# A change to a kernel

A Trainium2 kernel in raw Bass. Each change is traced through the code before it is run; then its result is given, and at the end why.

## The inputs

The reference program's inputs, by name, type and shape:

~~~text
dense_ctx: float32 [1024, 16]
ids: int32 [1024, 32]
tbl_0: float32 [125000, 64]
tbl_1: float32 [1000, 64]
tbl_2: float32 [125000, 64]
tbl_3: float32 [12500, 64]
tbl_4: float32 [125000, 64]
tbl_5: float32 [12500, 64]
tbl_6: float32 [1250, 64]
tbl_7: float32 [1000, 64]
tbl_8: float32 [12500, 64]
tbl_9: float32 [1000, 64]
tbl_10: float32 [12500, 64]
tbl_11: float32 [1000, 64]
tbl_12: float32 [12500, 64]
tbl_13: float32 [1250, 64]
tbl_14: float32 [1250, 64]
tbl_15: float32 [12500, 64]
tbl_16: float32 [12500, 64]
tbl_17: float32 [1000, 64]
tbl_18: float32 [12500, 64]
tbl_19: float32 [1250, 64]
tbl_20: float32 [1250, 64]
tbl_21: float32 [1000, 64]
tbl_22: float32 [1250, 64]
tbl_23: float32 [1250, 64]
tbl_24: float32 [1250, 64]
tbl_25: float32 [1250, 64]
tbl_26: float32 [1000, 64]
tbl_27: float32 [1000, 64]
tbl_28: float32 [1000, 64]
tbl_29: float32 [1000, 64]
tbl_30: float32 [1000, 64]
tbl_31: float32 [1000, 64]
W_top1: float32 [512, 512]
b_top1: float32 [512]
W_top2: float32 [512, 256]
b_top2: float32 [256]
W_top3: float32 [256, 1]
L0_rec_W: float32 [496, 64, 64]
~~~

## The kernel

This version passes the check below.

~~~python
import concourse.bass as bass
from concourse import mybir
from contextlib import ExitStack
FP32 = mybir.dt.float32
INT32 = mybir.dt.int32
ALU = mybir.AluOpType
ACT = mybir.ActivationFunctionType
FP32R = mybir.dt.float32r
BATCH, FIELDS, DIM, DENSE = 1024, 32, 64, 16
PAIRS = FIELDS * (FIELDS - 1) // 2
HID1, HID2 = 512, 256
PART = 128
HALF = 512
HALVES = BATCH // HALF
TILES = BATCH // PART
LEVELS = FIELDS // 2
KT = 4
O1, O2 = HID1 // PART, HID2 // PART
TURNS = [[(i, m) for m in range((i + 1) // 2, LEVELS)] for i in reversed(range(FIELDS))]
FIRST = [sum(len(t) for t in TURNS[:n]) for n in range(FIELDS + 1)]
BLOCKS = [b for t in TURNS for b in t]
NB = len(BLOCKS)
GROUP = 4
GROUPS = NB // GROUP
GROUPS_PER_KT = GROUPS // KT
CHUNK = 4
LAG = 2
AHEAD = 4
LRING, PRING, ROWRING, XRING, RAWRING = 3, 5, 5, 3, 3
def pair_row(i, j):
    return i * (2 * FIELDS - i - 1) // 2 + j - i - 1
def chunks(n):
    return (len(TURNS[n]) + CHUNK - 1) // CHUNK
CHUNKS_BEFORE = [sum(chunks(k) for k in range(n)) for n in range(FIELDS + 1)]
def prepares_after(n, k):
    return n + 1 < FIELDS and k == max(0, len(TURNS[n]) - AHEAD)
def ring_uses():
    u, of_field, of_block = 2, [0, 1], []
    for n, turn in enumerate(TURNS):
        for k in range(len(turn)):
            of_block.append(u)
            u += 1
            if prepares_after(n, k) and n + 1 > 1:
                of_field.append(u)
                u += 1
    return of_field, of_block, u
FIELD_USE, BLOCK_USE, TOP_USE = ring_uses()
USER = {**{u: ("field", n) for n, u in enumerate(FIELD_USE)}, **{u: ("block", b) for b, u in enumerate(BLOCK_USE)}}
def group_after(b):
    done = b - LAG
    return done // GROUP if done >= 0 and done % GROUP == GROUP - 1 else None
def groups_left():
    return [g for g in range(GROUPS) if GROUP * g + GROUP - 1 + LAG >= NB]
def place(b):
    g = b // GROUP
    return g // GROUPS_PER_KT, 32 * (b % GROUP) + 2 * (g % GROUPS_PER_KT)
def top1_runs(n):
    runs = {}
    for b in range(FIRST[n], FIRST[n + 1]):
        i, m = BLOCKS[b]
        part, at = place(b)
        for two in range(2):
            if 2 * m + two > i:
                runs.setdefault((part, b % GROUP, two), []).append((at + two, pair_row(i, 2 * m + two)))
    return [(part, *rows[0], len(rows)) for (part, _, _), rows in runs.items()]
def build(nc, dense_ctx, ids, tables, W_top1, b_top1, W_top2, b_top2, W_top3, W, y):
    ctx = ExitStack()
    with ctx:
        def sb(name, shape, dt=FP32):
            return ctx.enter_context(nc.sbuf_tensor(name, shape, dt))
        def sem(name):
            return ctx.enter_context(nc.semaphore(name))
        ids_sb = sb("ids_sb", [PART, TILES, FIELDS], INT32)
        dense_sb = sb("dense_sb", [PART, TILES, DENSE])
        rows = sb("rows", [PART, ROWRING, TILES, 2, DIM])
        xT = sb("xT", [PART, LEVELS, BATCH])
        xsplit = sb("xsplit", [PART, XRING, 2, BATCH], FP32R)
        wraw = sb("wraw", [PART, RAWRING, LEVELS * PART])
        wsplit = sb("wsplit", [PART, 2, LEVELS * PART], FP32R)
        prod = sb("prod", [PART, PRING, BATCH])
        w1 = sb("w1", [PART, KT, HID1])
        w1d = sb("w1d", [DENSE, HID1])
        w2 = sb("w2", [PART, O1, HID2])
        w3 = sb("w3", [PART, O2])
        b1 = sb("b1", [PART, O1])
        b2 = sb("b2", [PART, O2])
        zT = sb("zT", [PART, KT, BATCH])
        denseT = sb("denseT", [DENSE, BATCH])
        ident = sb("ident", [PART, PART])
        pick = sb("pick", [PART, 62])
        h1T, h2T = xT[:, 0:O1, :], xT[:, O1:O1 + O2, :]
        ysb = xT[0:1, O1 + O2, :]
        ring = ctx.enter_context(nc.psum_tensor("ring", [PART, LRING, HALVES, HALF], FP32))
        zacc = ctx.enter_context(nc.psum_tensor("zacc", [PART, HALVES, HALF], FP32))
        ids_in = sem("ids_in")
        dense_in = sem("dense_in")
        consts_in = sem("consts_in")
        w1_in = sem("w1_in")
        w1_zeroed = sem("w1_zeroed")
        pads_zeroed = sem("pads_zeroed")
        w_in = [sem(f"w_in{r}") for r in range(RAWRING)]
        w_high = sem("w_high")
        w_low = sem("w_low")
        rows_in = [sem(f"rows_in{r}") for r in range(ROWRING)]
        ident_zeroed = sem("ident_zeroed")
        ident_made = sem("ident_made")
        pick_zeroed = sem("pick_zeroed")
        pick_made = sem("pick_made")
        rows_twice = sem("rows_twice")
        x_transposed = sem("x_transposed")
        x_high = sem("x_high")
        x_low = sem("x_low")
        x_ready = sem("x_ready")
        dense_transposed = sem("dense_transposed")
        dense_ready = sem("dense_ready")
        left_ready = sem("left_ready")
        prod_ready = sem("prod_ready")
        groups_summed = sem("groups_summed")
        z_ready = sem("z_ready")
        h1_summed = sem("h1_summed")
        h1_ready = sem("h1_ready")
        h2_summed = sem("h2_summed")
        h2_ready = sem("h2_ready")
        y_summed = sem("y_summed")
        y_ready = sem("y_ready")
        y_out = sem("y_out")
        W1_DMAS = sum(len(top1_runs(n)) for n in range(FIELDS))
        block = ctx.enter_context(nc.Block())
        @block.sync
        def _(sp):
            sp.dma_start(ids_sb[:, :, :], ids.rearrange("(t p) f -> p t f", p=PART)).then_inc(ids_in, 16)
            for n in range(1, FIELDS):
                i = FIELDS - 1 - n
                at = DIM * (1 - i % 2)
                if n - RAWRING >= 1:
                    sp.wait_ge(w_low, CHUNKS_BEFORE[n - RAWRING + 1])
                for two in range(2):
                    sp.dma_start(
                        wraw[DIM * two:DIM * two + DIM, n % RAWRING, at:at + n * DIM].rearrange("d (p e) -> d p e", e=DIM),
                        W[pair_row(i, i + 1):pair_row(i, i + 1) + n, :, :].rearrange("p d e -> d p e"),
                    ).then_inc(w_in[n % RAWRING], 16)
                if n == 1:
                    sp.dma_start(dense_sb[:, :, :], dense_ctx.rearrange("(t p) k -> p t k", p=PART)).then_inc(dense_in, 16)
                    sp.wait_ge(w1_zeroed, 1)
                for part, partition, row, count in top1_runs(n):
                    sp.dma_start(w1[partition:partition + 2 * (count - 1) + 1:2, part, :],
                                 W_top1[row:row + 2 * GROUP * (count - 1) + 1:2 * GROUP, :]).then_inc(w1_in, 16)
            sp.dma_start(w1d[:, :], W_top1[PAIRS:PAIRS + DENSE, :]).then_inc(consts_in, 16)
            sp.dma_start(w2[:, :, :], W_top2.rearrange("(k p) n -> p k n", p=PART)).then_inc(consts_in, 16)
            sp.dma_start(w3[:, :], W_top3.rearrange("(k p) n -> p (k n)", p=PART),
                         allow_slow_non_contiguous=True).then_inc(consts_in, 16)
            sp.dma_start(b1[:, :], b_top1.rearrange("(k p) -> p k", p=PART),
                         allow_slow_non_contiguous=True).then_inc(consts_in, 16)
            sp.dma_start(b2[:, :], b_top2.rearrange("(k p) -> p k", p=PART),
                         allow_slow_non_contiguous=True).then_inc(consts_in, 16)
            sp.wait_ge(y_ready, 1)
            sp.dma_start(y.rearrange("b n -> n b"), ysb).then_inc(y_out, 16)
            sp.wait_ge(y_out, 16)
        @block.gpsimd
        def _(pool):
            nc.gpsimd.memset(ident[:, :], 0.0).then_inc(ident_zeroed, 1)
            pool.wait_ge(ident_zeroed, 1)
            nc.gpsimd.affine_select(out=ident[:, :], in_=ident[:, :], compare_op=ALU.not_equal, fill=1.0,
                                    base=0, pattern=[[-1, PART]], channel_multiplier=1).then_inc(ident_made, 1)
            pool.wait_ge(ids_in, 16)
            for n in range(FIELDS):
                f = FIELDS - 1 - n
                if n >= ROWRING:
                    pool.wait_ge(x_transposed, n - ROWRING + 1)
                for t in range(TILES):
                    nc.gpsimd.indirect_dma_start(
                        rows[:, n % ROWRING, t, 0, :], None, tables[f][:, :],
                        bass.IndirectOffsetOnAxis(ap=ids_sb[:, t, f:f + 1], axis=0),
                    ).then_inc(rows_in[n % ROWRING], 16)
        @block.tensor
        def _(pe):
            def wait_ring(u):
                if u < LRING:
                    return
                kind, k = USER[u - LRING]
                if kind == "block":
                    pe.wait_ge(prod_ready, k + 1)
                else:
                    pe.wait_ge(x_low, k + 1)
                    pe.wait_ge(x_ready, k + 1)
            def transpose_field(n):
                u = FIELD_USE[n]
                pe.wait_ge(rows_twice, n + 1)
                wait_ring(u)
                for t in range(TILES):
                    at = PART * (t % (TILES // HALVES))
                    last = nc.tensor.transpose(ring[:, u % LRING, t // (TILES // HALVES), at:at + PART],
                                               rows[:, n % ROWRING, t, :, :].rearrange("p a d -> p (a d)"), ident[:, :])
                last.then_inc(x_transposed, 1)
            def sum_group(g):
                part, k = g // GROUPS_PER_KT, g % GROUPS_PER_KT
                pe.wait_ge(prod_ready, GROUP * g + GROUP)
                if k == 0 and part > 0:
                    pe.wait_ge(z_ready, part)
                for h in range(HALVES):
                    for q in range(GROUP):
                        last = nc.tensor.matmul(zacc[32 * q:32 * q + 32, h, :], pick[:, 30 - 2 * k:62 - 2 * k],
                                                prod[:, (GROUP * g + q) % PRING, HALF * h:HALF * h + HALF],
                                                start=(k == 0), stop=(k == GROUPS_PER_KT - 1), skip_group_check=True)
                last.then_inc(groups_summed, 1)
            pe.wait_ge(ident_made, 1)
            pe.wait_ge(dense_in, 16)
            for t in range(TILES):
                at = PART * (t % (TILES // HALVES))
                last = nc.tensor.transpose(zacc[0:DENSE, t // (TILES // HALVES), at:at + PART], dense_sb[:, t, :], ident[:, :])
            last.then_inc(dense_transposed, 1)
            transpose_field(0)
            transpose_field(1)
            pe.wait_ge(dense_ready, 1)
            pe.wait_ge(pads_zeroed, 1)
            pe.wait_ge(pick_made, 2)
            for n, turn in enumerate(TURNS):
                if turn:
                    pe.wait_ge(x_low, n + 1)
                for k in range(len(turn)):
                    b = FIRST[n] + k
                    u = BLOCK_USE[b]
                    if k % CHUNK == 0:
                        pe.wait_ge(w_low, CHUNKS_BEFORE[n] + k // CHUNK + 1)
                    wait_ring(u)
                    for part in range(2):
                        for h in range(HALVES):
                            last = nc.tensor.matmul(ring[:, u % LRING, h, :], wsplit[:, n % 2, PART * k:PART * k + PART],
                                                    xsplit[:, n % XRING, 1 - part, HALF * h:HALF * h + HALF],
                                                    start=(part == 0), stop=(part == 1))
                    last.then_inc(left_ready, 1)
                    if prepares_after(n, k) and n + 1 > 1:
                        transpose_field(n + 1)
                    g = group_after(b)
                    if g is not None:
                        sum_group(g)
            for g in groups_left():
                sum_group(g)
            pe.wait_ge(prod_ready, NB)
            pe.wait_ge(w1_in, 16 * W1_DMAS)
            pe.wait_ge(consts_in, 16 * 5)
            for o in range(O1):
                cols = slice(PART * o, PART * o + PART)
                if o >= LRING:
                    pe.wait_ge(h1_ready, o - LRING + 1)
                for h in range(HALVES):
                    at = slice(HALF * h, HALF * h + HALF)
                    nc.tensor.matmul(ring[:, o % LRING, h, :], w1d[:, cols], denseT[:, at], start=True, stop=False)
                    for k in range(KT):
                        if o == 0 and h == 0:
                            pe.wait_ge(z_ready, k + 1)
                        last = nc.tensor.matmul(ring[:, o % LRING, h, :], w1[:, k, cols], zT[:, k, at],
                                                start=False, stop=(k == KT - 1))
                last.then_inc(h1_summed, 1)
            for o in range(O2):
                for h in range(HALVES):
                    for k in range(O1):
                        if o == 0 and h == 0:
                            pe.wait_ge(h1_ready, max(k, 1) + 1)
                        last = nc.tensor.matmul(ring[:, (O1 + o) % LRING, h, :], w2[:, k, PART * o:PART * o + PART],
                                                h1T[:, k, HALF * h:HALF * h + HALF], start=(k == 0), stop=(k == O1 - 1))
                last.then_inc(h2_summed, 1)
            for k in range(O2):
                pe.wait_ge(h2_ready, k + 1)
                for h in range(HALVES):
                    last = nc.tensor.matmul(ring[0:1, (O1 + O2) % LRING, h, :], w3[:, k:k + 1],
                                            h2T[:, k, HALF * h:HALF * h + HALF], start=(k == 0), stop=(k == O2 - 1))
            last.then_inc(y_summed, 1)
        @block.vector
        def _(dve):
            nc.vector.memset(pick[:, :], 0.0).then_inc(pick_zeroed, 1)
            nc.vector.memset(wsplit[:, 1, 0:DIM].bitcast(FP32), 0.0).then_inc(pads_zeroed, 1)
            nc.vector.memset(w1[:, :, :], 0.0).then_inc(w1_zeroed, 1)
            dve.wait_ge(pick_zeroed, 1)
            nc.vector.memset(pick[0:DIM, 30:31], 1.0).then_inc(pick_made, 1)
            nc.vector.memset(pick[DIM:PART, 31:32], 1.0).then_inc(pick_made, 1)
            def weights_low(n, c):
                dve.wait_ge(w_high, n)
                i = FIELDS - 1 - n
                first = DIM * (1 - i % 2) if c == 0 else PART * CHUNK * c
                cols = slice(first, PART * min(len(TURNS[n]), CHUNK * (c + 1)))
                nc.vector.tensor_tensor(wsplit[DIM:PART, n % 2, cols], wraw[DIM:PART, n % RAWRING, cols],
                                        wsplit[DIM:PART, n % 2, cols].bitcast(FP32), ALU.subtract).then_inc(w_low, 1)
            def field_low(n):
                dve.wait_ge(x_high, n + 1)
                dve.wait_ge(x_ready, n + 1)
                u = FIELD_USE[n]
                nc.vector.tensor_tensor(xsplit[:, n % XRING, 1, :], ring[:, u % LRING, :, :].rearrange("p h c -> p (h c)"),
                                        xsplit[:, n % XRING, 0, :].bitcast(FP32), ALU.subtract).then_inc(x_low, 1)
            weights_low(1, 0)
            field_low(0)
            field_low(1)
            for n, turn in enumerate(TURNS):
                for k, (i, m) in enumerate(turn):
                    b = FIRST[n] + k
                    u = BLOCK_USE[b]
                    dve.wait_ge(left_ready, b + 1)
                    if k == 0:
                        dve.wait_ge(x_ready, n + 1)
                    if b >= PRING:
                        dve.wait_ge(groups_summed, (b - PRING) // GROUP + 1)
                    nc.vector.tensor_tensor(prod[:, b % PRING, :], ring[:, u % LRING, :, :].rearrange("p h c -> p (h c)"),
                                            xT[:, m, :], ALU.mult).then_inc(prod_ready, 1)
                    if n + 1 < FIELDS:
                        for c in range(chunks(n + 1)):
                            if k == min(CHUNK * c, len(turn) - 1):
                                weights_low(n + 1, c)
                    if n + 1 < FIELDS and n + 1 > 1 and k == min(max(0, len(turn) - AHEAD) + 1, len(turn) - 1):
                        field_low(n + 1)
        @block.scalar
        def _(act):
            def copy_rows(n):
                act.wait_ge(rows_in[n % ROWRING], 16 * TILES * (n // ROWRING + 1))
                nc.scalar.copy(rows[:, n % ROWRING, :, 1, :], rows[:, n % ROWRING, :, 0, :]).then_inc(rows_twice, 1)
            def copy_field(n):
                u = FIELD_USE[n]
                act.wait_ge(x_transposed, n + 1)
                if n >= XRING:
                    act.wait_ge(left_ready, FIRST[n - XRING + 1])
                flat = ring[:, u % LRING, :, :].rearrange("p h c -> p (h c)")
                nc.scalar.copy(xsplit[:, n % XRING, 0, :], flat).then_inc(x_high, 1)
                f = FIELDS - 1 - n
                half = slice(DIM * (f % 2), DIM * (f % 2) + DIM)
                nc.scalar.copy(xT[half, f // 2, :], flat[half, :]).then_inc(x_ready, 1)
            def weights_high(n):
                i = FIELDS - 1 - n
                act.wait_ge(w_in[n % RAWRING], 32 * ((n - 1) // RAWRING + 1 if n % RAWRING else n // RAWRING))
                if n > 2:
                    act.wait_ge(left_ready, FIRST[n - 1])
                cols = slice(DIM * (1 - i % 2), PART * len(TURNS[n]))
                nc.scalar.copy(wsplit[:, n % 2, cols], wraw[:, n % RAWRING, cols]).then_inc(w_high, 1)
            def copy_part(g):
                part = g // GROUPS_PER_KT
                act.wait_ge(groups_summed, g + 1)
                nc.scalar.copy(zT[:, part, :], zacc[:, :, :].rearrange("p h c -> p (h c)")).then_inc(z_ready, 1)
            weights_high(1)
            act.wait_ge(dense_transposed, 1)
            nc.scalar.copy(denseT[:, :], zacc[0:DENSE, :, :].rearrange("p h c -> p (h c)")).then_inc(dense_ready, 1)
            copy_rows(0)
            copy_field(0)
            copy_rows(1)
            copy_field(1)
            for n, turn in enumerate(TURNS):
                if turn and n + 1 < FIELDS:
                    weights_high(n + 1)
                    copy_rows(n + 1)
                for k in range(len(turn)):
                    if prepares_after(n, k) and n + 1 > 1:
                        copy_field(n + 1)
                    g = group_after(FIRST[n] + k)
                    if g is not None and g % GROUPS_PER_KT == GROUPS_PER_KT - 1:
                        copy_part(g)
            copy_part(GROUPS - 1)
            act.wait_ge(consts_in, 16 * 5)
            for o in range(O1):
                act.wait_ge(h1_summed, o + 1)
                nc.scalar.activation(h1T[:, o, :], ring[:, o % LRING, :, :].rearrange("p h c -> p (h c)"), ACT.Relu,
                                     bias=b1[:, o:o + 1]).then_inc(h1_ready, 1)
            for o in range(O2):
                act.wait_ge(h2_summed, o + 1)
                nc.scalar.activation(h2T[:, o, :], ring[:, (O1 + o) % LRING, :, :].rearrange("p h c -> p (h c)"), ACT.Relu,
                                     bias=b2[:, o:o + 1]).then_inc(h2_ready, 1)
            act.wait_ge(y_summed, 1)
            nc.scalar.copy(ysb, ring[0:1, (O1 + O2) % LRING, :, :].rearrange("p h c -> p (h c)")).then_inc(y_ready, 1)
TABLES = [f"tbl_{f}" for f in range(FIELDS)]
INPUTS = ["dense_ctx", "ids", *TABLES, "W_top1", "b_top1", "W_top2", "b_top2", "W_top3", "L0_rec_W"]
def kernel(**inputs):
    import numpy as np
    import concourse.bacc as bacc
    from concourse.bass_utils import run_bass_kernel_spmd
    nc = bacc.Bacc("TRN2", target_bir_lowering=False, num_devices=1)
    arrays, aps = {}, {}
    for name in INPUTS:
        a = np.ascontiguousarray(inputs[name])
        arrays[f"in_{name}"] = a
        aps[name] = nc.dram_tensor(f"in_{name}", a.shape, mybir.dt.from_np(a.dtype), kind="ExternalInput").ap()
    y = nc.dram_tensor("out_y", (BATCH, 1), FP32, kind="ExternalOutput").ap()
    build(nc, aps["dense_ctx"], aps["ids"], [aps[t] for t in TABLES], aps["W_top1"], aps["b_top1"],
          aps["W_top2"], aps["b_top2"], aps["W_top3"], aps["L0_rec_W"], y)
    r = run_bass_kernel_spmd(nc, [arrays], core_ids=[0])
    return r.results[0]["out_y"]
~~~

## The check

Each version is built for the chip and then run in the instruction-level simulator with its race detector on. The run must end, and the outputs must be finite and agree with the reference within bounds. A version can fail by a data race, a semaphore race, a deadlock, NaN or inf, wrong values, a read of memory that it has not written, or a refusal by the build. The simulator fills memory that was never written with NaN and refuses most reads of bytes that still belong to an earlier tile.

## Change 1, to the kernel above

~~~diff
--- before.py
+++ after.py
@@ -24,31 +24,37 @@
 GROUPS = NB // GROUP
 GROUPS_PER_KT = GROUPS // KT
 CHUNK = 4
-LAG = 2
+LAG = 3
+POOL_FROM = 18
 AHEAD = 4
-LRING, PRING, ROWRING, XRING, RAWRING = 3, 5, 5, 3, 3
+LRING, PRING, ROWRING, XRING, RAWRING = 3, 8, 4, 3, 2
 def pair_row(i, j):
     return i * (2 * FIELDS - i - 1) // 2 + j - i - 1
 def chunks(n):
     return (len(TURNS[n]) + CHUNK - 1) // CHUNK
+def weights_chunk(n, c, size=CHUNK):
+    first = DIM * (n % 2) if c == 0 else PART * size * c
+    return slice(first, PART * min(len(TURNS[n]), size * (c + 1)))
 CHUNKS_BEFORE = [sum(chunks(k) for k in range(n)) for n in range(FIELDS + 1)]
-def prepares_after(n, k):
-    return n + 1 < FIELDS and k == max(0, len(TURNS[n]) - AHEAD)
+def group_after(b):
+    done = b - LAG
+    return done // GROUP if done >= 0 and done % GROUP == GROUP - 1 else None
+def prepared_after(n):
+    late = max(0, len(TURNS[n]) - AHEAD)
+    return max([k for k in range(late + 1) if group_after(FIRST[n] + k) is not None][-1:] or [late])
+PREPARED_AFTER = [None] + [prepared_after(n) for n in range(1, FIELDS - 1)] + [None]
 def ring_uses():
     u, of_field, of_block = 2, [0, 1], []
     for n, turn in enumerate(TURNS):
         for k in range(len(turn)):
             of_block.append(u)
             u += 1
-            if prepares_after(n, k) and n + 1 > 1:
+            if k == PREPARED_AFTER[n]:
                 of_field.append(u)
                 u += 1
     return of_field, of_block, u
 FIELD_USE, BLOCK_USE, TOP_USE = ring_uses()
 USER = {**{u: ("field", n) for n, u in enumerate(FIELD_USE)}, **{u: ("block", b) for b, u in enumerate(BLOCK_USE)}}
-def group_after(b):
-    done = b - LAG
-    return done // GROUP if done >= 0 and done % GROUP == GROUP - 1 else None
 def groups_left():
     return [g for g in range(GROUPS) if GROUP * g + GROUP - 1 + LAG >= NB]
 def place(b):
@@ -101,6 +107,7 @@
         w_in = [sem(f"w_in{r}") for r in range(RAWRING)]
         w_high = sem("w_high")
         w_low = sem("w_low")
+        w_low_pool = sem("w_low_pool")
         rows_in = [sem(f"rows_in{r}") for r in range(ROWRING)]
         ident_zeroed = sem("ident_zeroed")
         ident_made = sem("ident_made")
@@ -132,8 +139,11 @@
             for n in range(1, FIELDS):
                 i = FIELDS - 1 - n
                 at = DIM * (1 - i % 2)
-                if n - RAWRING >= 1:
-                    sp.wait_ge(w_low, CHUNKS_BEFORE[n - RAWRING + 1])
+                old = n - RAWRING
+                if old >= POOL_FROM:
+                    sp.wait_ge(w_low_pool, old - POOL_FROM + 1)
+                elif old >= 1:
+                    sp.wait_ge(w_low, CHUNKS_BEFORE[old + 1])
                 for two in range(2):
                     sp.dma_start(
                         wraw[DIM * two:DIM * two + DIM, n % RAWRING, at:at + n * DIM].rearrange("d (p e) -> d p e", e=DIM),
@@ -163,8 +173,18 @@
             nc.gpsimd.affine_select(out=ident[:, :], in_=ident[:, :], compare_op=ALU.not_equal, fill=1.0,
                                     base=0, pattern=[[-1, PART]], channel_multiplier=1).then_inc(ident_made, 1)
             pool.wait_ge(ids_in, 16)
+            def weights_low(n):
+                pool.wait_ge(w_high, n)
+                cols = weights_chunk(n, 0, LEVELS)
+                nc.gpsimd.tensor_tensor(wsplit[DIM:PART, n % 2, cols], wraw[DIM:PART, n % RAWRING, cols],
+                                        wsplit[DIM:PART, n % 2, cols].bitcast(FP32), ALU.subtract).then_inc(w_low_pool, 1)
+            def gathered(n):
+                pool.wait_ge(rows_in[n % ROWRING], 16 * TILES * (n // ROWRING + 1))
             for n in range(FIELDS):
                 f = FIELDS - 1 - n
+                if n - ROWRING >= POOL_FROM:
+                    gathered(n - 1)
+                    weights_low(n - ROWRING)
                 if n >= ROWRING:
                     pool.wait_ge(x_transposed, n - ROWRING + 1)
                 for t in range(TILES):
@@ -172,6 +192,9 @@
                         rows[:, n % ROWRING, t, 0, :], None, tables[f][:, :],
                         bass.IndirectOffsetOnAxis(ap=ids_sb[:, t, f:f + 1], axis=0),
                     ).then_inc(rows_in[n % ROWRING], 16)
+            gathered(FIELDS - 1)
+            for n in range(FIELDS - ROWRING, FIELDS):
+                weights_low(n)
         @block.tensor
         def _(pe):
             def wait_ring(u):
@@ -220,7 +243,9 @@
                 for k in range(len(turn)):
                     b = FIRST[n] + k
                     u = BLOCK_USE[b]
-                    if k % CHUNK == 0:
+                    if n >= POOL_FROM and k == 0:
+                        pe.wait_ge(w_low_pool, n - POOL_FROM + 1)
+                    if n < POOL_FROM and k % CHUNK == 0:
                         pe.wait_ge(w_low, CHUNKS_BEFORE[n] + k // CHUNK + 1)
                     wait_ring(u)
                     for part in range(2):
@@ -229,7 +254,7 @@
                                                     xsplit[:, n % XRING, 1 - part, HALF * h:HALF * h + HALF],
                                                     start=(part == 0), stop=(part == 1))
                     last.then_inc(left_ready, 1)
-                    if prepares_after(n, k) and n + 1 > 1:
+                    if k == PREPARED_AFTER[n]:
                         transpose_field(n + 1)
                     g = group_after(b)
                     if g is not None:
@@ -276,9 +301,7 @@
             nc.vector.memset(pick[DIM:PART, 31:32], 1.0).then_inc(pick_made, 1)
             def weights_low(n, c):
                 dve.wait_ge(w_high, n)
-                i = FIELDS - 1 - n
-                first = DIM * (1 - i % 2) if c == 0 else PART * CHUNK * c
-                cols = slice(first, PART * min(len(TURNS[n]), CHUNK * (c + 1)))
+                cols = weights_chunk(n, c)
                 nc.vector.tensor_tensor(wsplit[DIM:PART, n % 2, cols], wraw[DIM:PART, n % RAWRING, cols],
                                         wsplit[DIM:PART, n % 2, cols].bitcast(FP32), ALU.subtract).then_inc(w_low, 1)
             def field_low(n):
@@ -301,11 +324,11 @@
                         dve.wait_ge(groups_summed, (b - PRING) // GROUP + 1)
                     nc.vector.tensor_tensor(prod[:, b % PRING, :], ring[:, u % LRING, :, :].rearrange("p h c -> p (h c)"),
                                             xT[:, m, :], ALU.mult).then_inc(prod_ready, 1)
-                    if n + 1 < FIELDS:
+                    if n + 1 < POOL_FROM:
                         for c in range(chunks(n + 1)):
                             if k == min(CHUNK * c, len(turn) - 1):
                                 weights_low(n + 1, c)
-                    if n + 1 < FIELDS and n + 1 > 1 and k == min(max(0, len(turn) - AHEAD) + 1, len(turn) - 1):
+                    if k == PREPARED_AFTER[n]:
                         field_low(n + 1)
         @block.scalar
         def _(act):
@@ -324,7 +347,7 @@
                 nc.scalar.copy(xT[half, f // 2, :], flat[half, :]).then_inc(x_ready, 1)
             def weights_high(n):
                 i = FIELDS - 1 - n
-                act.wait_ge(w_in[n % RAWRING], 32 * ((n - 1) // RAWRING + 1 if n % RAWRING else n // RAWRING))
+                act.wait_ge(w_in[n % RAWRING], 32 * ((n - 1) // RAWRING + 1))
                 if n > 2:
                     act.wait_ge(left_ready, FIRST[n - 1])
                 cols = slice(DIM * (1 - i % 2), PART * len(TURNS[n]))
@@ -345,7 +368,7 @@
                     weights_high(n + 1)
                     copy_rows(n + 1)
                 for k in range(len(turn)):
-                    if prepares_after(n, k) and n + 1 > 1:
+                    if k == PREPARED_AFTER[n]:
                         copy_field(n + 1)
                     g = group_after(FIRST[n] + k)
                     if g is not None and g % GROUPS_PER_KT == GROUPS_PER_KT - 1:
~~~

### Trace

1. The hunks, in order.
- Constants: LAG 2→3, POOL_FROM=18, PRING 5→8, ROWRING 5→4, RAWRING 3→2. New `weights_chunk` and `PREPARED_AFTER`; `group_after` moves up.
- `ring_uses` takes its field points from `PREPARED_AFTER`.
- New semaphore `w_low_pool`.
- SP: the wait before reloading `wraw` splits between `w_low` and `w_low_pool`.
- Pool: `weights_low` and `gathered`, placed between gathers and after the last.
- PE: the weight wait splits at turn 18, and transposes follow `PREPARED_AFTER`.
- DVE: low weights only for turns below 18; `field_low` moves to the transpose's own k.
- ACT: new `w_in` count and new `copy_field` point.

2. Base numbers. Turn n has (n+1)//2 blocks. FIRST is 0, 1, 2, 4, 6, 9 for n=1..6, then FIRST[16]=64, [17]=72, [18]=81, [22]=121, [27]=182, [31]=240, NB=256. The name order is legal: `group_after` and FIRST stand before `prepared_after` is called, and PREPARED_AFTER has 1+30+1=32 entries, so index 31 gives None and matches no k.

3. Space. `prod` gains three slots of 4096 B = 12288. `rows` loses 8·2·64·4 = 4096. `wraw` loses 16·128·4 = 8192. The net change is 0 bytes, so the total stays that of the passing version.

4. Are all groups still summed? With LAG 3, `group_after(b)` gives g at b=4g+6: b=6→0, b=66→15, b=254→62. `groups_left` needs 4g+6>=256, so only g=63. All 64 are present and in order. `copy_part` on ACT falls at b=66, 130, 194 and at the end, the same points as the PE's.

5. Is a `prod` slot overwritten early? Block b writes slot b%8 and waits `groups_summed` for `(b - PRING) // GROUP + 1`. b=8 waits 1, and group 0 covers block 0. b=255 waits 62, and group 61 covers blocks 244..247, block 247 being the old occupant. Can it lock? Block 8 on DVE needs sum 0, issued on PE after block 6's matmul; the sum needs prod_ready 4. DVE can reach block 7 without that sum, and of the ring PE block 6 needs only the use three back. No cycle.

6. Ring order. Uses: field 0→0, field 1→1, block 0→2, field 2→3, block 1→4, field 3→5, block 2→6, field 4→7, block 3→8, block 4→9, field 5→10. Use 6 waits on use 3 through `x_low`>=3 and `x_ready`>=3; use 10 waits on use 7, field 4. DVE now performs `field_low(n+1)` right after the product of the same k, so its order is exactly the use order, and PE waits for use u-3 only. In turn 16, late=4 and b=66 gives k=2, so field 17 follows block 66 on PE, DVE and ACT alike. PE transposes before sum 15 and ACT does `copy_field(17)` before `copy_part(15)`: consistent. In turn 22, b=126 gives k=5 with `copy_part(31)` later at k=9. In turn 27, k=8 and `copy_part(47)` at k=12. Every turn from 1 to 30 has exactly one such k, within its length.

7. Could an earlier field copy touch live data? `copy_field(n+1)` writes `xT` level (30-n)//2, while turn n reads levels from (32-n)//2 up; these are disjoint. The `xsplit` slot was last read by turn n-2, and ACT waits left_ready FIRST[n-1] for field n+1. DVE waits both `x_high` and `x_ready` before reading the same ring banks, so ACT and DVE do not meet in one bank.

8. `wraw` with two slots. SP at n=3 waits w_low CHUNKS_BEFORE[2]=1, the low part of turn 1. At n=19, old=17 waits CHUNKS_BEFORE[18], everything DVE will ever add. At n=20, old=18 waits w_low_pool 1; at n=31, old=29 waits 12, which is weights 18..29. Low work follows `w_high`, so ACT's read of the slot is covered too. Does `32 * ((n - 1) // RAWRING + 1)` fit? n=1→32 (slot 1), n=2→32 (slot 0), n=3→64, n=4→64, n=31→512 (16 loads of slot 1). It matches. A later load on the same semaphore is issued only after the previous one was waited for, so increments do not mix.

9. `rows` with four slots. Gather n waits x_transposed n-3, that is field n-4 transposed. Counts: field 31 waits 16·8·8=1024, and slot 3 receives eight fields of 128. `gathered(n-1)` waits for work already issued; the next increment of that semaphore comes from gather n+3, later on Pool's own queue. The count is exact.

10. The new Pool work. At n=22 Pool does gathered(21), `weights_low(18)` with w_high>=18, then waits x_transposed 19. At n=31 it does weights 27; the tail does 28, 29, 30, 31. All of 18..31 occur once, 14 increments, and PE waits up to 31-18+1=14. Does a cycle exist? Weights n stand behind gather n+3, which needs field n-1 transposed, in turn n-2. `w_high` n comes at the start of ACT's turn n-1, before `copy_rows(n)`, and needs left_ready FIRST[n-1] plus load n. Load n needs low work n-2, two positions earlier on Pool. Rows n were gathered at Pool position n, behind low work n-4 only. Everything points backward, so the deadlock question ends without a loop.

11. Races on `wsplit`. Pool writes partitions 64..127 of slot n%2. Turn n-2's matmuls are finished through ACT's left_ready wait, and `w_high` orders the read after ACT. ACT's `weights_high(30)` waits FIRST[29], matmuls of turn 28, which waited for w_low_pool 11. PE's wait also implies the high halves.

12. Columns: `DIM * (n % 2)` equals the old DIM·(1-i%2), as i=31-n. With size 16, turn 19 covers 64..1280 and turn 31 covers 64..2048; the odd pad 0..64 of slot 1 stays zero from `pads_zeroed`. No element is left unsplit.

13. Legality on Pool. The operands are all SBUF, starting at partition 64 with 64 partitions. The Trainium skill, in its GPSIMD reference, bars PSUM and warns that consecutive Pool instructions are not ordered between cores. Here each core reads its own 16 partitions, and the data came from ACT and DMA under waits. An FP32R output on Pool is not described by the Trainium skill; fp32 arithmetic for elementwise work is. This remains the one open point. The shared port with DVE costs time only: the SBUF page has one side block until the other ends.

14. DVE hunk: `n + 1 < POOL_FROM` leaves turns 2..17 plus `weights_low(1, 0)`; PE's `w_low` waits stop at turn 17 as well. Every chunk c of turn n+1 still finds k=min(4c, len-1).

15. Weighing: counts, slots and orders all close. The riskiest new access is Pool's write into `wsplit`, closed by `pool.wait_ge(w_high, n)` and `pe.wait_ge(w_low_pool, n - POOL_FROM + 1)`. What remains is a possible build objection to FP32R on Pool. The forecast is a pass.

Verdict before the run: it passes the check (chance of passing: 88 in 100).

### Result

The version failed with a data race.

~~~text
RaceCondition: Serialization hazard (Pool instruction with Q7 core 0 reading SBUF partitions 64-79 then Pool instruction with Q7 core 4 reading SBUF partitions 64-79): the earlier instruction is Pool instruction #184 and engine Pool is only synchronized with Pool instructions through #7 when the current instruction issues; two Q7 cores both reading, or both writing, the same 16 SBUF partitions at the same time can corrupt data and hang the Pool engine (seen on trn2 hardware). Make the Pool engine wait for the earlier instruction's completion before it issues the current one.
Earlier instruction:
I-946 :  PL TensorTensor wait:S[w_high]>=18 out=[dt.float32r@wsplit_set+262144:[[4096, 64], [1, 1152]]] in=[dt.float32@wraw_set+262144:[[4096, 64], [1, 1152]], dt.float32@wsplit_set+262144:[[4096, 64], [1, 1152]]] op=AluOpType.subtract  update:S[w_low_pool]++1
Current instruction:
I-950 :  PL DMACopy out=[dt.float32@rows_set+2048:[[4096, 128], [1, 64]]] in=[dt.float32@in_tbl_9_set:[[64, 1000], [1, 64]], dt.int32@ids_sb_set+9:[[256, 128], [1, 1]], R[Pool_last_index_948]] queue=qPoolDynamic mode=Copy oob_is_err=True cce_op=AluOpType.bypass single_packet=False ant_dge_precooked=False  update:S[rows_in2]+=16
~~~

## Trying a fix

The message names Pool instruction #184, I-946, the subtraction of `weights_low(18)`, and I-950, a gather from `in_tbl_9`, which is field 22. The subtraction's operands start at partition 64, and Q7 cores count from the operand's start, so its core 0 reads partitions 64-79. The gather reads `ids_sb` over 128 partitions from 0, so its core 4 reads 64-79. At n = 22 only `pool.wait_ge(x_transposed, n - ROWRING + 1)` stands between them, and that does not cover the subtraction. The added `weights_low(n - ROWRING)` before the gathers sets this off; the same pair recurs at n = 23 to 31. A repair can make Pool wait for each subtraction's own `w_low_pool` count. Placed inside `weights_low`, one line covers every call, the tail included.

~~~diff
--- before.py
+++ after.py
@@ -179,4 +179,5 @@
                 nc.gpsimd.tensor_tensor(wsplit[DIM:PART, n % 2, cols], wraw[DIM:PART, n % RAWRING, cols],
                                         wsplit[DIM:PART, n % 2, cols].bitcast(FP32), ALU.subtract).then_inc(w_low_pool, 1)
+                pool.wait_ge(w_low_pool, n - POOL_FROM + 1)
             def gathered(n):
                 pool.wait_ge(rows_in[n % ROWRING], 16 * TILES * (n // ROWRING + 1))
~~~

Subtraction n is increment n - 17 of `w_low_pool`, exactly the count awaited, so the following gather issues only after it has finished. The opposite order, gathers before a subtraction, is already covered by `gathered`. The new wait depends only on work Pool has issued, so it closes no cycle, and memory is unchanged. The remaining risk is a fault beyond I-950 that the first one hid, such as a later race or wrong values; the counts give no sign of one. Chance of passing: 88 in 100.

The patched version passed the check.

The run confirms that the wait removes the reported hazard, and the check found no later fault behind it; the patched version was not run on a chip. The patch cures the fault and keeps the change. It gives up the overlap between a subtraction on Pool and the gathers after it. In the tail its waits add order not needed against the reported hazard, since those subtractions all start at partition 64. No other printed place needs mending.

## Why change 1 failed

The deciding rule comes from the message: two Q7 cores must not both read, or both write, the same 16 partitions at once. The Trainium skill's GPSIMD reference adds that consecutive Pool instructions are no barrier between cores. Before the change every Pool instruction started at partition 0, so the core maps agreed. The message reports the hazard from trn2 hardware; the failing version was not run on a chip.

The trace in hindsight. Step 13 went wrong. It cited the lack of a barrier between cores, then closed with "Here each core reads its own 16 partitions". That applied the start-0 map to an operand that starts at `DIM` = 64, and checked only where its data came from. It never paired `weights_low` with the gather issued after it, whose index operand `ids_sb[:, t, f:f + 1]` starts at partition 0.

Step 9 treated `gathered(n - 1)` as a count only. That wait orders earlier gathers before the subtraction, and no printed wait of the failing version orders the subtraction before the next gathers. Step 10 traced the same sequence at n=22, but only for a cycle; its 14 increments and its finding of no loop hold. Step 15 then said that orders all close, and left only the FP32R build question open.

The patched version adds the missing direction inside `weights_low` itself, so that no caller can leave it out.

To carry over. When Pool instructions have operands that start at different partitions, work out which core touches each 16 partitions from each operand's start, gather indices included. Where two different cores would both read or both write the same 16 partitions, or one would read what the other wrote, Pool must know that the earlier instruction has completed before it issues the later one. Check this in both orders, compute before gather and gather before compute.
